# A change to a kernel

A Trainium2 kernel in raw Bass. Each change is traced through the code before it is run; then its result is given, and at the end why.

## The inputs

From the reference program:

~~~python
kernel_name = 'mk_lm_tower_d1_tok_ids1024_r4_df337a'
~~~

The reference program's inputs, by name, type and shape:

~~~text
x: int32 [8, 512]
L0_tok_weight: float32 [8000, 256]
L0_attn_w_aq: float32 [256, 8, 128]
L0_attn_w_ak: float32 [256, 8, 128]
L0_attn_w_av: float32 [256, 8, 128]
L0_attn_w_ao: float32 [8, 128, 256]
L0_ffn_Wr: float32 [256, 8]
L0_ffn_W1: float32 [8, 256, 1024]
L0_ffn_b1: float32 [8, 1024]
L0_ffn_W2: float32 [8, 1024, 256]
L0_ffn_b2: float32 [8, 256]
~~~

## The kernel

This version passes the check below. Parts that the changes do not touch are left out, as marked.

~~~python
import concourse.bass as bass
from concourse import mybir
from concourse.alu_op_type import AluOpType as ALU
from contextlib import ExitStack
F32 = mybir.dt.float32
F32R = mybir.dt.float32r
BF16 = mybir.dt.bfloat16
I32 = mybir.dt.int32
ACT = mybir.ActivationFunctionType
AX = mybir.AxisListType
P = 128
B, T, M = 8, 512, 256
H, D = 8, 128
VOCAB = 8000
N = B * T
TB = T // P
KT = M // P
NB = N // P
E, DI, TOPK = 8, 1024, 1024
EPS = 1e-5
ROWS = [(3, 0, 0, 0), (2, 1, 0, 512), (0, 1, 384, 896), (1, 0, 0, 1024)]
# ... lines 22 to 28 left out
def build_attention(nc, a, ident, h2, x2, wr, shared):
    ctx = ExitStack()
    with ctx:
        def sb(name, shape, dt=F32):
            return ctx.enter_context(nc.sbuf_tensor(name, shape, dt))
        def sem(name):
            return ctx.enter_context(nc.semaphore(name))
# ... lines 36 to 41 left out
        neg_half = sb("neg_half", [P, TB])
# ... lines 43 to 46 left out
        stats = sb("stats", [P, TB, 6])
        mean_var = sb("mean_var", [P, TB, 2])
        rstd = sb("rstd", [P, TB])
# ... lines 50 to 52 left out
        xT = [sb(f"xT_{p}", [P, KT, T], F32R) for p in ("hi", "lo")]
# ... lines 54 to 75 left out
        block = ctx.enter_context(nc.Block())
        def after(eng, name, count):
            if isinstance(count, int) and count <= 0:
                return
            eng.wait_ge(s[name], count)
# ... lines 81 to 94 left out
        def _(sp):
            sp.dma_start(ids[:], a["ids"][0]).then_inc(s["ids_in"], 16)
            sp.dma_start(wraw["q"], wsrc["q"]).then_inc(s["wq_in"], 16)
            sp.dma_start(ident[:], a["ident"][:, :]).then_inc(s["tables_in"], 16)
            sp.dma_start(mask_f, a["mask"][:, :]).then_inc(s["tables_in"], 16)
            sp.dma_start(rope_k[:], a["rope"][:, :, :]).then_inc(s["tables_in"], 16)
            sp.wait_ge(s["emb_in"], 16 * TB)
            for k in "kv":
                sp.dma_start(wraw[k], wsrc[k]).then_inc(s[f"w{k}_in"], 16)
            sp.dma_start(wraw_o, a["wo"].rearrange("h d m -> d h m")).then_inc(s["wo_in"], 16)
            sp.dma_start(wr[:], a["wr"].rearrange("(t p) e -> p t e", p=P))\
                .then_inc(s["wr_in"], 16)
            def store_h2(b):
                after(sp, "r_evac", b + 1)
                sp.dma_start(out_b[:, bass.ds(b * TB, TB), :], h2[:]).then_inc(s["h2_out"], 16)
            def store_x2(b):
                after(sp, "x2_ready", TB * (b + 1))
                sp.dma_start(rows_b[:, bass.ds(b * TB, TB), 0:M], x2[:, bass.ds(b * TB, TB), :])\
                    .then_inc(s["x2_out"], 16)
            def body(b, slots, ok):
                if not (isinstance(b, int) and b == 0):
                    store_h2(b - 1)
                after(sp, "r_evac", b)
                after(sp, "emb_in", (b + 1) * 16 * TB)
                sp.dma_start(emb_res[:], emb[:]).then_inc(s["res_in"], 16)
                if len(slots) == H:
                    sp.dma_start(ids[:], a["ids"][b + 1]).then_inc(s["ids_in"], 16)
                if not (isinstance(b, int) and b == 0):
                    store_x2(b - 1)
            batches(sp, body)
            store_h2(B - 1)
        @block.gpsimd
        def _(pool):
# ... lines 128 to 153 left out
            def norm(b, h, ks):
                alone(pool)
                for k in ks:
                    ib, _, _, col = ROWS[k]
# ... lines 158 to 160 left out
            def add(b, h, x):
# ... lines 162 to 165 left out
            def low(b, h, x):
# ... lines 167 to 169 left out
                nc.gpsimd.tensor_tensor(out[1][:, h % 2, :], cos[:], out[0][:, h % 2, :].bitcast(F32),
                                        ALU.subtract).then_inc(s[f"{x}_lo"], 1)
# ... lines 172 to 200 left out
        def _(act):
            def hi_of(out, in_, name):
                nc.scalar.activation(out, in_, ACT.Copy).then_inc(s[name], 1)
            act.wait_ge(s["tables_in"], 48)
            nc.scalar.activation(ident_bf[:], ident[:], ACT.Copy).then_inc(s["w_hi"], 1)
            nc.scalar.activation(mask_bf[:], mask_f, ACT.Copy).then_inc(s["w_hi"], 1)
# ... lines 207 to 212 left out
            def exp(b, h, k):
# ... lines 214 to 218 left out
                nc.scalar.activation(prob[:, h % 2, col:col + w], s_ps[bk][:, pc:pc + w], ACT.Exp,
                                     bias=row_min[:, h % 2, k:k + 1], scale=-1.0,
                                     accum_out=row_sum[:, h % 2, k:k + 1]).then_inc(s["exp_done"], 1)
# ... lines 222 to 280 left out
        def _(dve):
# ... lines 282 to 284 left out
            def stats_of(b, blocks):
                after(dve, "emb_in", (b + 1) * 16 * TB)
                for tb in blocks:
                    nc.vector.bn_stats(stats[:, tb, :], emb[:, tb, :]).then_inc(s["stats_done"], 1)
# ... lines 289 to 322 left out
            def minimum(b, h, k):
                n = b * H + h
                ib, bk, pc, _ = ROWS[k]
                nc.vector.tensor_reduce(row_min[:, h % 2, k:k + 1], s_ps[bk][:, pc:pc + (ib + 1) * P],
                                        AX.X, ALU.min).then_inc(s["s_min"], 1)
# ... lines 328 to 351 left out
            def normalise2(b, blocks):
# ... lines 353 to 355 left out
                for tb in blocks:
                    nc.vector.tensor_scalar(
                        x2[:, bass.ds(b * TB + tb, 1), :].rearrange("p o m -> p (o m)"),
                        h2[:, tb, :], mean_var2[:, tb, 0:1], rstd2[:, tb:tb + 1],
                        ALU.subtract, ALU.mult).then_inc(s["x2_ready"], 1)
# ... lines 361 to 435 left out
        def _(pe):
# ... lines 437 to 465 left out
            def values(b, h, i):
# ... lines 467 to 469 left out
                products(proj_ps[i][:], [([t[:, kt, jb * P:(jb + 1) * P] for t in xT],
                                          [w[:, kt, g * 512:(g + 1) * 512] for w in w_qkv["v"]])
                                         for kt in range(KT)]).then_inc(s["v_proj"], 1)
            def scores(b, h, ks):
                n = b * H + h
                for k in ks:
                    ib, bk, pc, _ = ROWS[k]
# ... lines 477 to 568 left out
            batches(pe, body)
LIST_A = 32
CH = TOPK // P
# ... lines 572 to 733 stand in the diff
        iota_i = sb("iota_i", [P, LIST_A], I32)
        iota32 = sb("iota32", [P, LIST_A], BF16)
        blk_i = sb("blk_i", [P, NB], I32)
        blk_no = sb("blk_no", [P, NB], BF16)
        tok_i = sb("tok_i", [P, 1], I32)
        tok_no = sb("tok_no", [P, 1])
# ... lines 740 to 743 left out
        tokens = [sb(f"tokens{e}", [P, CH], I32) for e in range(E)]
        raw1, raw2 = sb("raw1", [P, KT, DI]), sb("raw2", [P, DT, M])
        w1 = [[sb(f"w1_{i}{p}", [P, KT, DI], F32R) for p in ("hi", "lo")] for i in range(2)]
        w2 = [[sb(f"w2_{i}{p}", [P, DT, M], F32R) for p in ("hi", "lo")] for i in range(2)]
# ... lines 748 to 755 stand in the diff
        hT = [sb(f"hT_{p}", [P, 4, HALF], F32R) for p in ("hi", "lo")]
        y = [sb(f"y{i}", [P, TB, M]) for i in range(2)]
# ... lines 758 to 765 stand in the diff
        def after(eng, name, count):
            if isinstance(count, int) and count <= 0:
                return
            eng.wait_ge(s[name], count)
        def alone(eng):
# ... lines 771 to 777 stand in the diff
                body(e, e % 2, e + 1 < E, e + 2 < E)
        def wide(x):
# ... lines 780 to 813 stand in the diff
                after(pool, "gate_ready", e - 1)
                alone(pool)
                for c in range(CH):
# ... lines 817 to 819 left out
            def add(e, i, half):
# ... lines 821 to 824 left out
                for c in range(TB):
                    nc.gpsimd.tensor_scalar(y[half][:, c, :], y[half][:, c, :],
                                            gate[i][:, TB * half + c:TB * half + c + 1], 1.0,
                                            ALU.mult, ALU.mult).then_inc(s["y_gated"], 1)
# ... lines 829 to 831 left out
                for c in range(TB):
                    after(pool, "y_gated", TB * u + c + 1)
                    alone(pool)
                    pool.indirect_dma_start(a["out"][:, :],
                                            bass.IndirectOffsetOnAxis(
                                                tokens[e][:, TB * half + c:TB * half + c + 1], 0),
# ... lines 838 to 843 stand in the diff
                if e > 0:
                    add(e - 1, 1 - i, 1)
                if more2:
# ... lines 847 to 851 left out
        def _(dve):
            step = [0]
            def chained(ins):
# ... lines 855 to 940 stand in the diff
                def spread(x):
                    return x[:, bass.ds(e, 1), :].rearrange("p o b -> p (o b)").unsqueeze(2)\
                        .to_broadcast([P, NB, LIST_A])
                nc.vector.tensor_tensor(hot_a[:], spread(at_a), wide_iota, ALU.is_equal)
                nc.vector.tensor_tensor(hot_b[:, :, 0, :], spread(at_b), wide_iota, ALU.is_equal)\
                    .then_inc(s["l_chain"], 1)
                dve.wait_ge(s["l_chain"], e * 3 + (chain0 + 1))
                nc.vector.tensor_scalar(hot_b[:, :, 1, :], hot_b[:, :, 0, :], tok_no[:, 0:1], None,
                                        ALU.mult)
                nc.vector.tensor_tensor(hot_b[:, :, 2, :], hot_b[:, :, 0, :],
                                        blk_no[:].unsqueeze(2).to_broadcast([P, NB, LIST_A]),
                                        ALU.mult).then_inc(s["hot_ready"], 1)
            def write_list(e, i):
                after(dve, "listed", e + 1)
                nc.vector.tensor_copy(list_tok[:], l_ps[0:LIST_A, 0:LIST_A]).then_inc(s["l_chain"], 1)
                dve.wait_ge(s["l_chain"], e * 3 + (chain0 + 2))
                nc.vector.scalar_tensor_tensor(list_f[:], l_ps[0:LIST_A, LIST_A:2 * LIST_A], float(P),
                                               list_tok[:], ALU.mult, ALU.add)\
                    .then_inc(s["l_chain"], 1)
                dve.wait_ge(s["l_chain"], e * 3 + (chain0 + 3))
# ... lines 961 to 964 left out
                last.then_inc(s["tok_ready"], 1)
            def low(out, in_, hi, name):
                nc.vector.tensor_tensor(out, in_, hi.bitcast(F32), ALU.subtract)\
# ... lines 968 to 974 stand in the diff
                after(dve, "h_hi", STEPS * (e - 1))
                nc.vector.tensor_scalar(b1_e[i][:], b1[:, bass.ds(e * DT, DT)], 1.0, None, ALU.mult)\
                    .then_inc(s["b1_ready"], 1)
            def gates(e, i):
# ... lines 979 to 981 left out
                nc.vector.tensor_scalar(gate[i][:],
                                        got[i][:, :, bass.ds(e + M, 1)].rearrange("p c o -> p (c o)"),
                                        1.0, None, ALU.mult).then_inc(s["gate_ready"], 1)
            def xt_low(e, i, f):
                g, kt = divmod(f, 2)
                after(dve, "e_xt_hi", 4 * e + f + 1)
                cols = slice(g * HALF, (g + 1) * HALF)
                low(xT[i][1][:, kt, cols], x_ps[:], xT[i][0][:, kt, cols], "e_xt_lo")
# ... lines 990 to 995 stand in the diff
                        y[half][:, 2 * k:2 * k + 2, :],
# ... lines 997 to 1010 stand in the diff
                for t in range(STEPS):
                    k = e * STEPS + t
                    if more and t >= 12:
# ... lines 1014 to 1040 left out
        def _(act):
            def hi_of(out, in_, name):
                nc.scalar.activation(out, in_, ACT.Copy).then_inc(s[name], 1)
            def split_weights(e, i, which):
                raw, w = ((raw1, w1), (raw2, w2))[which]
                after(act, "raw_in", 32 * (e + 1))
                after(act, "down_done", STEPS * (e - 1))
                hi_of(w[i][0][:], raw[:], "w_hi2")
            def xt_high(e, i, f):
                g, kt = divmod(f, 2)
# ... lines 1051 to 1058 stand in the diff
                after(act, "b1_ready", e + 2)
                for t in range(STEPS):
                    k = e * STEPS + t
                    if more and t >= 12:
                        xt_high(e + 1, 1 - i, t - 12)
                    if isinstance(e, int) and e == 0 and t in (3, 4):
                        xt_high(0, 0, t - 1)
                    bias = b1_e[i][:, t % DT:t % DT + 1]
                    after(act, "up_done", k + 1)
                    after(act, "h_lo", k - 1)
                    nc.scalar.activation(hid[:, t % 2, :], up_ps[t % 2][:], ACT.Gelu, bias=bias)
                    after(act, "down_done", k - (RING - 1))
                    nc.scalar.activation(hT[0][:, t % RING, :], up_ps[t % 2][:], ACT.Gelu,
                                         bias=bias).then_inc(s["h_hi"], 1)
                    if more:
                        if t in (5, 7):
                            split_weights(e + 1, 1 - i, (t - 5) // 2)
            experts(act, body)
# ... lines 1077 to 1105 stand in the diff
                for t in range(NB):
                    last = nc.tensor.matmul(l_ps[0:LIST_A, 0:2 * LIST_A], hot_a[:, t, :],
                                            hot_b[:, t, 1:3, :].rearrange("p k b -> p (k b)"),
                                            start=t == 0, stop=t == NB - 1)
                last.then_inc(s["listed"], 1)
            def turn(e, i, f):
                g, kt = divmod(f, 2)
# ... lines 1113 to 1117 left out
                last.then_inc(s["e_xt_tr"], 1)
            def up(e, i, t):
                k = e * STEPS + t
                half, dt = divmod(t, DT)
# ... lines 1122 to 1128 left out
                last.then_inc(s["up_done"], 1)
            def down(e, i, t):
                k = e * STEPS + t
                half, dt = divmod(t, DT)
# ... lines 1133 to 1142 left out
                last.then_inc(s["down_done"], 1)
# ... lines 1144 to 1168 left out
def build(nc, a):
    ctx = ExitStack()
    with ctx:
        def sb(name, shape):
            return ctx.enter_context(nc.sbuf_tensor(name, shape, F32))
        score, score_rows = sb("score", [P, E, NB]), sb("score_rows", [P, NB, E])
        ident = sb("ident", [P, P])
        shared = {n: ctx.enter_context(nc.semaphore(n))
                  for n in "wr_in x2_ready h2_out x2_out score_out".split()}
# ... lines 1178 to 1185 stand in the diff
    import concourse.bacc as bacc
    from concourse.bass_utils import run_bass_kernel_spmd
    half = D // 2
    freqs = np.power(np.float32(10000.0), -np.arange(half, dtype=np.float32) / np.float32(half))
# ... lines 1190 to 1210 left out
    a["rows"] = nc.dram_tensor("routed_rows", (N, ROW), F32, kind="Internal").ap()
# ... lines 1212 to 1214 left out
~~~

## The check

Each version is built for the chip and then run in the instruction-level simulator with its race detector on. The run must end, and the outputs must be finite and agree with the reference within bounds. A version can fail by a data race, a semaphore race, a deadlock, NaN or inf, wrong values, a read of memory that it has not written, or a refusal by the build. The simulator fills memory that was never written with NaN and refuses most reads of bytes that still belong to an earlier tile.

## Change 1, to the kernel above

~~~diff
--- before.py
+++ after.py
@@ -572,162 +572,43 @@
 HALF = 512
 DT = DI // P
 ROW = M + E
-def build_router(nc, a, ident, h2, x2, wr, score, score_rows, shared):
-    ctx = ExitStack()
-    with ctx:
-        def sb(name, shape, dt=F32):
-            return ctx.enter_context(nc.sbuf_tensor(name, shape, dt))
-        NG = NB // TB
-        xT = sb("r_xT", [P, 2, KT, TB * P])
-        lT = sb("r_lT", [E, 2, TB * P])
-        top = sb("r_top", [P, NB])
-        total = sb("r_total", [P, NB])
-        logit = sb("r_logit", [P, NB, E])
-        stats, mean_var = sb("r_stats", [P, TB, 6]), sb("r_mean_var", [P, TB, 2])
-        rstd, neg_half = sb("r_rstd", [P, TB]), sb("r_neg_half", [P, TB])
-        x_ps = [[ctx.enter_context(nc.psum_tensor(f"rx{i}{kt}", [P, TB * P], F32))
-                 for kt in range(KT)] for i in range(2)]
-        lT_ps = [ctx.enter_context(nc.psum_tensor(f"r_lT_ps{i}", [E, TB * P], F32))
-                 for i in range(2)]
-        l_ps = ctx.enter_context(nc.psum_tensor("r_logits", [P, NB, E], F32))
-        names = "r_tr r_copy0 r_copy1 r_logitsT r_lT r_logits_done r_step r_exp r_score r_const r_aggr r_eps r_rstd".split()
-        s = {n: ctx.enter_context(nc.semaphore(n)) for n in names} | shared
-        block = ctx.enter_context(nc.Block())
-        @block.sync
-        def _(sp):
-            sp.wait_ge(s["x2_ready"], NB)
-            sp.dma_start(a["rows"].rearrange("(b p) m -> p b m", p=P)[:, NB - TB:NB, 0:M],
-                         x2[:, NB - TB:NB, :]).then_inc(s["x2_out"], 16)
-            sp.wait_ge(s["r_score"], 1)
-            sp.dma_start(a["rows"].rearrange("(b p) m -> p b m", p=P)[:, :, M:ROW],
-                         score_rows[:]).then_inc(s["score_out"], 16)
-            sp.wait_ge(s["h2_out"], 16 * B)
-            sp.wait_ge(s["x2_out"], 16 * B)
-        @block.gpsimd
-        def _(pool):
-            nc.gpsimd.memset(neg_half[:], -0.5).then_inc(s["r_const"], 1)
-            pool.wait_ge(s["r_const"], 1)
-            pool.wait_ge(s["r_aggr"], 1)
-            nc.gpsimd.tensor_scalar(rstd[:], mean_var[:, :, 1], EPS, None, ALU.add)\
-                .then_inc(s["r_eps"], 1)
-            pool.wait_ge(s["r_eps"], 1)
-            nc.gpsimd.tensor_tensor(rstd[:], rstd[:], neg_half[:], ALU.pow)\
-                .then_inc(s["r_rstd"], 1)
-        @block.vector
-        def _(dve):
-            step = [0]
-            def chained(ins):
-                step[0] += 1
-                ins.then_inc(s["r_step"], 1)
-                dve.wait_ge(s["r_step"], step[0])
-            def copy_half(g):
-                dve.wait_ge(s["r_tr"], 2 * g + 2)
-                if g >= 2:
-                    dve.wait_ge(s["r_logitsT"], g - 1)
-                nc.vector.tensor_copy(xT[:, g % 2, 1, :], x_ps[g % 2][1][:])\
-                    .then_inc(s["r_copy1"], 1)
-            for tb in range(TB):
-                last = nc.vector.bn_stats(stats[:, tb, :], h2[:, tb, :])
-            chained(last)
-            for tb in range(TB):
-                last = nc.vector.bn_aggr(mean_var[:, tb, :], stats[:, tb, :])
-            last.then_inc(s["r_aggr"], 1)
-            for g in range(2):
-                copy_half(g)
-            dve.wait_ge(s["r_rstd"], 1)
-            for tb in range(TB):
-                nc.vector.tensor_scalar(x2[:, NB - TB + tb, :], h2[:, tb, :], mean_var[:, tb, 0:1],
-                                        rstd[:, tb:tb + 1], ALU.subtract, ALU.mult)\
-                    .then_inc(s["x2_ready"], 1)
-            for g in range(2, NG):
-                copy_half(g)
-            dve.wait_ge(s["r_logits_done"], NG)
-            chained(nc.vector.tensor_reduce(top[:], l_ps[:], AX.X, ALU.max))
-            nc.vector.tensor_tensor(logit[:], l_ps[:], top[:].unsqueeze(2).to_broadcast([P, NB, E]),
-                                    ALU.subtract).then_inc(s["r_exp"], 1)
-            dve.wait_ge(s["r_exp"], 2)
-            chained(nc.vector.tensor_reduce(total[:], logit[:], AX.X, ALU.add))
-            chained(nc.vector.reciprocal(total[:], total[:]))
-            nc.vector.tensor_tensor(score_rows[:], logit[:],
-                                    total[:].unsqueeze(2).to_broadcast([P, NB, E]), ALU.mult)\
-                .then_inc(s["r_score"], 1)
-            nc.vector.tensor_tensor(score[:].rearrange("p e b -> p b e"), logit[:],
-                                    total[:].unsqueeze(2).to_broadcast([P, NB, E]), ALU.mult)\
-                .then_inc(s["r_score"], 1)
-        @block.scalar
-        def _(act):
-            for g in range(NG + 1):
-                if g < NG:
-                    act.wait_ge(s["r_tr"], 2 * g + 1)
-                    if g >= 2:
-                        act.wait_ge(s["r_logitsT"], g - 1)
-                    nc.scalar.activation(xT[:, g % 2, 0, :], x_ps[g % 2][0][:], ACT.Copy)\
-                        .then_inc(s["r_copy0"], 1)
-                if g >= 1:
-                    u = g - 1
-                    act.wait_ge(s["r_logitsT"], u + 1)
-                    if u >= 2:
-                        act.wait_ge(s["r_logits_done"], u - 1)
-                    nc.scalar.activation(lT[:, u % 2, :], lT_ps[u % 2][:], ACT.Copy)\
-                        .then_inc(s["r_lT"], 1)
-            act.wait_ge(s["r_exp"], 1)
-            nc.scalar.activation(logit[:], logit[:], ACT.Exp).then_inc(s["r_exp"], 1)
-        @block.tensor
-        def _(pe):
-            pe.wait_ge(s["wr_in"], 16)
-            for g in range(NG + 2):
-                if g < NG:
-                    pe.wait_ge(s["x2_ready"], TB * (g + 1))
-                    for kt in range(KT):
-                        if g >= 2:
-                            pe.wait_ge(s[f"r_copy{kt}"], g - 1)
-                        for tb in range(TB):
-                            last = nc.tensor.transpose(x_ps[g % 2][kt][:, tb * P:(tb + 1) * P],
-                                                       x2[:, TB * g + tb, kt * P:(kt + 1) * P],
-                                                       ident[:])
-                        last.then_inc(s["r_tr"], 1)
-                if 1 <= g <= NG:
-                    u = g - 1
-                    if u >= 2:
-                        pe.wait_ge(s["r_lT"], u - 1)
-                    for kt in range(KT):
-                        pe.wait_ge(s[f"r_copy{kt}"], u + 1)
-                        last = nc.tensor.matmul(lT_ps[u % 2][:], wr[:, kt, :], xT[:, u % 2, kt, :],
-                                                start=kt == 0, stop=kt == KT - 1)
-                    last.then_inc(s["r_logitsT"], 1)
-                if g >= 2:
-                    u = g - 2
-                    pe.wait_ge(s["r_lT"], u + 1)
-                    for tb in range(TB):
-                        last = nc.tensor.transpose(l_ps[:, TB * u + tb, :],
-                                                   lT[:, u % 2, tb * P:(tb + 1) * P],
-                                                   ident[0:E, 0:E])
-                    last.then_inc(s["r_logits_done"], 1)
-def build_experts(nc, a, ident, score, shared):
+def build_middle(nc, a, ident, h2, x2, wr, score, score_rows, shared):
     ctx = ExitStack()
     with ctx:
         def sb(name, shape, dt=F32):
             return ctx.enter_context(nc.sbuf_tensor(name, shape, dt))
         def ps(name, shape=(P, 512)):
             return ctx.enter_context(nc.psum_tensor(name, list(shape), F32))
+        NG = NB // TB
+        EB = NB // 16
+        top, total_e = sb("r_top", [P, NB]), sb("r_total", [P, NB])
+        logit = sb("r_logit", [P, NB, E])
+        stats, mean_var = sb("r_stats", [P, TB, 6]), sb("r_mean_var", [P, TB, 2])
+        rstd, neg_half = sb("r_rstd", [P, TB]), sb("r_neg_half", [P, TB])
         groups_f, groups = sb("groups_f", [P, 2, P]), sb("groups", [P, 2, P], BF16)
-        EH = 2
-        scoreT = sb("scoreT", [P, EH, P])
-        least = sb("least", [P, EH], I32)
-        step_bits = sb("step_bits", [P, 3, EH], I32)
-        step_f = sb("step_f", [P, EH])
-        cand = sb("cand", [P, 3, EH], I32)
-        hits = sb("hits", [P, 3, EH, P], BF16)
-        count_bf = sb("count_bf", [P, 3, EH], BF16)
-        enough = sb("enough", [P, 3, EH])
-        steps = sb("steps", [P, EH])
-        steps_i = sb("steps_i", [P, EH], I32)
-        above, equal = sb("above", [P, EH, P]), sb("equal", [P, EH, P])
-        chosen = sb("chosen", [P, EH, P])
-        need = sb("need", [P, EH])
-        base = sb("base", [P, EH])
-        rank = sb("rank", [P, EH, P])
-        all_ones = sb("all_ones", [P, P])
+        expert_i, expert_f = sb("expert_i", [P, E, P // E], I32), sb("expert_f", [P, P])
+        own_i, own_f = sb("own_i", [P, 1], I32), sb("own_f", [P, 1])
+        x2_flat = x2[:].rearrange("p b m -> p (b m)")
+        taken = [0]
+        def from_x2(size):
+            taken[0] += size
+            return x2_flat[:, taken[0] - size:taken[0]]
+        scoreT = sb("scoreT", [P, 2 * P])
+        least = sb("least", [P, 1], I32)
+        ITERATIONS = 15
+        step_bits = sb("step_bits", [P, ITERATIONS, 3], I32)
+        cand = sb("cand", [P, 3], I32)
+        hits = sb("hits", [P, 3, 2 * P], BF16)
+        count_bf = sb("count_bf", [P, 3], BF16)
+        enough = sb("enough", [P, 3])
+        steps = sb("steps", [P, 1])
+        steps_i = sb("steps_i", [P, 1], I32)
+        above, equal = from_x2(2 * P), from_x2(2 * P)
+        chosen = from_x2(2 * P)
+        need = sb("need", [P, 1])
+        base = sb("base", [P, 1])
+        rank = sb("rank", [P, 2, P])
+        all_ones = sb("all_ones", [P, 2 * P])
         place = sb("place", [P, E, NB], I32)
         place_a, place_b = sb("place_a", [P, E, NB], I32), sb("place_b", [P, E, NB], I32)
         at_a, at_b = sb("at_a", [P, E, NB], BF16), sb("at_b", [P, E, NB], BF16)
@@ -748,8 +629,8 @@
         b1_rows = sb("b1_rows", [E * DT, P])
         b1 = sb("b1", [P, E * DT])
         b1_e = [sb(f"b1_e{i}", [P, DT]) for i in range(2)]
-        b2 = sb("b2", [P, E, M])
-        got = [sb(f"got{i}", [P, CH, ROW]) for i in range(2)]
+        b2 = from_x2(E * M).rearrange("p (e m) -> p e m", m=M)
+        got = [from_x2(CH * ROW).rearrange("p (c m) -> p c m", m=ROW) for i in range(2)]
         gate = [sb(f"gate{i}", [P, CH]) for i in range(2)]
         xT = [[sb(f"e_xT{i}{p}", [P, KT, TOPK], F32R) for p in ("hi", "lo")] for i in range(2)]
         hid = sb("hid", [P, 2, HALF])
@@ -758,8 +639,14 @@
         up_ps = [ps("up0"), ps("up1")]
         y_ps = [[ps("y00"), ps("y01")], [ps("y10"), ps("y11")]]
         x_ps, l_ps = ps("x_ps"), ps("l_ps")
-        names = """c_in b2_in c_const c_step counted totalled marked ranked turned b1_tr b1_ready
-            raw_in w_hi2 w_lo2 up_done down_done h_hi h_lo e_xt_tr e_xt_hi e_xt_lo hot_ready listed
+        r_xT = [y[i][:].rearrange("p (k t) m -> p k (t m)", k=KT) for i in range(2)]
+        r_lT = [hid[0:E, i, :] for i in range(2)]
+        r_x_ps = y_ps
+        r_lT_ps = [up_ps[i][0:E, :] for i in range(2)]
+        r_l_ps = l_ps[:, 0:NB * E].rearrange("p (b e) -> p b e", e=E)
+        names = """r_tr r_copy0 r_copy1 r_logitsT r_lT r_logits_done r_step r_exp r_score r_const r_aggr r_eps
+            r_rstd c_in b2_in c_const c_step c_groups s_step counted totalled marked ranked turned b1_tr b1_ready
+            w_hi0 raw_in w_hi2 w_lo2 up_done down_done h_hi h_lo e_xt_tr e_xt_hi e_xt_lo hot_ready listed
             tok_ready rows_in00 rows_in01 rows_in10 rows_in11 gate_ready y_b2 y_gated added0 added1 l_chain e_apart""".split()
         s = {n: ctx.enter_context(nc.semaphore(n)) for n in names} | shared
         block = ctx.enter_context(nc.Block())
@@ -771,7 +658,6 @@
             eng.sem_inc(s["e_apart"], 1)
         STEPS = 2 * DT
         RING = 4
-        ITERATIONS = 15
         LAG = 2
         def experts(eng, body):
             for e in range(E):
@@ -780,34 +666,53 @@
             return x.unsqueeze(2).to_broadcast([P, E, NB])
         @block.sync
         def _(sp):
-            sp.dma_start(groups_f[:], a["groups"][:, :, :]).then_inc(s["c_in"], 16)
-            sp.dma_start(b1_rows[:], a["b1"].rearrange("e (t p) -> (e t) p", p=P))\
-                .then_inc(s["c_in"], 16)
-            sp.dma_start(b2[:], a["b2"].rearrange("(o e) m -> o e m", o=1).to_broadcast([P, E, M]))\
-                .then_inc(s["b2_in"], 16)
             def load(e):
                 after(sp, "w_lo2", 2 * e)
                 sp.dma_start(raw1[:], a["w1"][e].rearrange("(t p) n -> p t n", p=P))\
                     .then_inc(s["raw_in"], 16)
                 sp.dma_start(raw2[:], a["w2"][e].rearrange("(t p) m -> p t m", p=P))\
                     .then_inc(s["raw_in"], 16)
+            sp.dma_start(groups_f[:], a["groups"][:, :, :]).then_inc(s["c_in"], 16)
+            sp.dma_start(b1_rows[:], a["b1"].rearrange("e (t p) -> (e t) p", p=P))\
+                .then_inc(s["c_in"], 16)
             load(0)
+            sp.wait_ge(s["x2_ready"], NB)
+            sp.dma_start(a["rows"].rearrange("(b p) m -> p b m", p=P)[:, NB - TB:NB, 0:M],
+                         x2[:, NB - TB:NB, :]).then_inc(s["x2_out"], 16)
+            sp.wait_ge(s["r_score"], 1)
+            sp.dma_start(a["rows"].rearrange("(b p) m -> p b m", p=P)[:, :, M:ROW],
+                         score_rows[:]).then_inc(s["score_out"], 16)
+            sp.wait_ge(s["r_tr"], 2 * NG)
+            sp.wait_ge(s["x2_out"], 16 * B)
+            sp.dma_start(b2, a["b2"].rearrange("(o e) m -> o e m", o=1).to_broadcast([P, E, M]))\
+                .then_inc(s["b2_in"], 16)
             experts(sp, lambda e, i, more, more2: load(e + 1) if more else None)
             for half in range(2):
                 sp.wait_ge(s[f"added{half}"], 16 * TB * E)
         @block.gpsimd
         def _(pool):
+            nc.gpsimd.memset(neg_half[:], -0.5).then_inc(s["r_const"], 1)
+            nc.gpsimd.iota(expert_i[:], [[1, E], [0, P // E]], base=0, channel_multiplier=0)\
+                .then_inc(s["c_const"], 1)
+            nc.gpsimd.iota(tok_i[:], [[1, 1]], base=0, channel_multiplier=1)\
+                .then_inc(s["c_const"], 1)
+            pool.wait_ge(s["r_const"], 1)
+            pool.wait_ge(s["r_aggr"], 1)
+            nc.gpsimd.tensor_scalar(rstd[:], mean_var[:, :, 1], EPS, None, ALU.add)\
+                .then_inc(s["r_eps"], 1)
+            pool.wait_ge(s["r_eps"], 1)
+            nc.gpsimd.tensor_tensor(rstd[:], rstd[:], neg_half[:], ALU.pow)\
+                .then_inc(s["r_rstd"], 1)
             nc.gpsimd.iota(iota_i[:], [[1, LIST_A]], base=0, channel_multiplier=0)\
                 .then_inc(s["c_const"], 1)
             nc.gpsimd.iota(blk_i[:], [[1, NB]], base=0, channel_multiplier=0)\
                 .then_inc(s["c_const"], 1)
-            nc.gpsimd.iota(tok_i[:], [[1, 1]], base=0, channel_multiplier=1)\
-                .then_inc(s["c_const"], 1)
             nc.gpsimd.memset(all_ones[:], 1.0).then_inc(s["c_const"], 1)
             nc.gpsimd.memset(least[:], 0).then_inc(s["c_const"], 1)
-            nc.gpsimd.memset(step_f[:], float(1 << 28)).then_inc(s["c_const"], 1)
-            for k in range(3):
-                nc.gpsimd.memset(step_bits[:, k, :], (k + 1) << 28).then_inc(s["c_const"], 1)
+            for r in range(ITERATIONS):
+                for k in range(3):
+                    nc.gpsimd.memset(step_bits[:, r, k:k + 1], (k + 1) << (28 - 2 * r))\
+                        .then_inc(s["c_const"], 1)
             def gather(e, i):
                 after(pool, "tok_ready", e + 1)
                 after(pool, "e_xt_tr", 4 * (e - 1))
@@ -838,6 +743,8 @@
                                             y[half][:, c, :], None, compute_op=ALU.add)\
                         .then_inc(s[f"added{half}"], 16)
             pool.wait_ge(s["score_out"], 16)
+            pool.wait_ge(s["h2_out"], 16 * B)
+            pool.wait_ge(s["x2_out"], 16 * B)
             gather(0, 0)
             gather(1, 1)
             def body(e, i, more, more2):
@@ -855,86 +762,130 @@
                 step[0] += 1
                 ins.then_inc(s["c_step"], 1)
                 dve.wait_ge(s["c_step"], step[0])
-            dve.wait_ge(s["c_const"], 9)
-            nc.vector.tensor_copy(iota32[:], iota_i[:]).then_inc(s["l_chain"], 1)
-            nc.vector.tensor_copy(blk_no[:], blk_i[:])
-            chained(nc.vector.tensor_copy(tok_no[:], tok_i[:]))
+            def copy_half(g):
+                dve.wait_ge(s["r_tr"], 2 * g + 2)
+                if g >= 2:
+                    dve.wait_ge(s["r_logitsT"], g - 1)
+                nc.vector.tensor_copy(r_xT[g % 2][:, 1, :], r_x_ps[g % 2][1][:])\
+                    .then_inc(s["r_copy1"], 1)
+            def first_low(which, half):
+                raw, w = ((raw1, w1), (raw2, w2))[which]
+                n = (KT, DT)[which] // 2
+                rows = slice(half * n, (half + 1) * n)
+                dve.wait_ge(s["w_hi0"], 2 * which + half + 1)
+                last = nc.vector.tensor_tensor(w[0][1][:, rows, :], raw[:, rows, :],
+                                               w[0][0][:, rows, :].bitcast(F32), ALU.subtract)
+                if half:
+                    last.then_inc(s["w_lo2"], 1)
+            for tb in range(TB):
+                last = nc.vector.bn_stats(stats[:, tb, :], h2[:, tb, :])
+            chained(last)
+            for tb in range(TB):
+                last = nc.vector.bn_aggr(mean_var[:, tb, :], stats[:, tb, :])
+            last.then_inc(s["r_aggr"], 1)
+            for g in range(2):
+                copy_half(g)
+            dve.wait_ge(s["r_rstd"], 1)
+            for tb in range(TB):
+                nc.vector.tensor_scalar(x2[:, NB - TB + tb, :], h2[:, tb, :], mean_var[:, tb, 0:1],
+                                        rstd[:, tb:tb + 1], ALU.subtract, ALU.mult)\
+                    .then_inc(s["x2_ready"], 1)
+            for g in range(2, NG):
+                copy_half(g)
+                if g == 2:
+                    dve.wait_ge(s["c_in"], 32)
+                    dve.wait_ge(s["c_const"], 2)
+                    nc.vector.tensor_scalar(own_i[:], tok_i[:], 4, None, ALU.logical_shift_right)
+                    nc.vector.tensor_copy(tok_no[:], tok_i[:])
+                    chained(nc.vector.tensor_copy(expert_f[:],
+                                                  expert_i[:].rearrange("p e j -> p (e j)")))
+                    chained(nc.vector.tensor_copy(own_f[:], own_i[:]))
+                    chained(nc.vector.tensor_scalar(expert_f[:], expert_f[:], own_f[:, 0:1], None,
+                                                    ALU.is_equal))
+                    nc.vector.tensor_copy(groups[:, 0, :], expert_f[:])
+                    nc.vector.tensor_tensor(groups[:, 1, :], expert_f[:], groups_f[:, 1, :], ALU.mult)\
+                        .then_inc(s["c_groups"], 1)
+                if g == 3:
+                    dve.wait_ge(s["b1_tr"], 1)
+                    nc.vector.tensor_copy(b1[:], x_ps[:, 0:E * DT]).then_inc(s["b1_ready"], 1)
+                if g == 4:
+                    dve.wait_ge(s["c_const"], 6 + 3 * ITERATIONS)
+                    nc.vector.tensor_copy(iota32[:], iota_i[:])
+                    chained(nc.vector.tensor_copy(blk_no[:], blk_i[:]))
+                if g >= 4:
+                    first_low((g - 4) // 2, g % 2)
+            dve.wait_ge(s["r_logits_done"], NG)
+            chained(nc.vector.tensor_reduce(top[:], r_l_ps, AX.X, ALU.max))
+            nc.vector.tensor_tensor(logit[:], r_l_ps, top[:].unsqueeze(2).to_broadcast([P, NB, E]),
+                                    ALU.subtract).then_inc(s["r_exp"], 1)
+            dve.wait_ge(s["r_exp"], 2)
+            chained(nc.vector.tensor_reduce(total_e[:], logit[:], AX.X, ALU.add))
+            chained(nc.vector.reciprocal(total_e[:], total_e[:]))
+            nc.vector.tensor_tensor(score[:].rearrange("p e b -> p b e"), logit[:],
+                                    total_e[:].unsqueeze(2).to_broadcast([P, NB, E]), ALU.mult)\
+                .then_inc(s["r_score"], 1)
+            nc.vector.tensor_tensor(score_rows[:], logit[:],
+                                    total_e[:].unsqueeze(2).to_broadcast([P, NB, E]), ALU.mult)\
+                .then_inc(s["r_score"], 1)
             dve.wait_ge(s["turned"], 1)
-            nc.vector.tensor_copy(scoreT[:].rearrange("p g t -> p (g t)"), x_ps[:, 0:EH * P])
-            dve.wait_ge(s["c_in"], 32)
-            chained(nc.vector.tensor_copy(groups[:], groups_f[:]))
-            dve.wait_ge(s["b1_tr"], 1)
-            nc.vector.tensor_copy(b1[:], l_ps[:, 0:E * DT]).then_inc(s["b1_ready"], 1)
-            with dve.Fori(0, ITERATIONS) as r:
-                dve.wait_ge(s["l_chain"], r * 4 + 1)
-                nc.vector.tensor_tensor(cand[:], step_bits[:],
-                                        least[:].unsqueeze(1).to_broadcast([P, 3, EH]),
-                                        ALU.bitwise_or).then_inc(s["l_chain"], 1)
-                dve.wait_ge(s["l_chain"], r * 4 + 2)
-                with nc.allow_low_precision(reason="counts up to 128 are exact in bfloat16"):
+            nc.vector.tensor_copy(scoreT[:], x_ps[:, 0:2 * P]).then_inc(s["s_step"], 1)
+            for r in range(ITERATIONS):
+                dve.wait_ge(s["s_step"], 4 * r + 1)
+                nc.vector.tensor_tensor(cand[:], step_bits[:, r, :], least[:].to_broadcast([P, 3]),
+                                        ALU.bitwise_or).then_inc(s["s_step"], 1)
+                dve.wait_ge(s["s_step"], 4 * r + 2)
+                with nc.allow_low_precision(reason="counts up to 256 are exact in bfloat16"):
                     for k in range(3):
-                        for g in range(EH):
-                            last = nc.vector.tensor_scalar(
-                                hits[:, k, g, :], scoreT[:, g, :],
-                                cand[:, k, g:g + 1].bitcast(F32), None, ALU.is_ge, ALU.add,
-                                accum_out=count_bf[:, k, g:g + 1])
+                        last = nc.vector.tensor_scalar(hits[:, k, :], scoreT[:],
+                                                       cand[:, k:k + 1].bitcast(F32), None,
+                                                       ALU.is_ge, ALU.add,
+                                                       accum_out=count_bf[:, k:k + 1])
                 last.then_inc(s["counted"], 1)
-                nc.vector.tensor_scalar(step_bits[:], step_bits[:], 2, None,
-                                        ALU.logical_shift_right)
                 dve.wait_ge(s["totalled"], r + 1)
-                for g in range(EH):
-                    last = nc.vector.tensor_scalar(
-                        enough[:, :, g], l_ps[:, 0:3 * EH].rearrange("p (k g) -> p k g", g=EH)[:, :, g],
-                        float(TOPK), None, ALU.is_ge, ALU.add, accum_out=steps[:, g:g + 1])
-                last.then_inc(s["l_chain"], 1)
-                dve.wait_ge(s["l_chain"], r * 4 + 3)
-                nc.vector.tensor_tensor(steps_i[:], steps[:], step_f[:], ALU.mult)\
-                    .then_inc(s["l_chain"], 1)
-                dve.wait_ge(s["l_chain"], r * 4 + 4)
-                nc.vector.tensor_scalar(step_f[:], step_f[:], 0.25, None, ALU.mult)
+                nc.vector.tensor_scalar(enough[:], l_ps[:, 0:3], float(TOPK), None, ALU.is_ge, ALU.add,
+                                        accum_out=steps[:]).then_inc(s["s_step"], 1)
+                dve.wait_ge(s["s_step"], 4 * r + 3)
+                nc.vector.tensor_scalar(steps_i[:], steps[:], float(1 << (28 - 2 * r)), None, ALU.mult)\
+                    .then_inc(s["s_step"], 1)
+                dve.wait_ge(s["s_step"], 4 * r + 4)
                 nc.vector.tensor_tensor(least[:], least[:], steps_i[:], ALU.bitwise_or)\
-                    .then_inc(s["l_chain"], 1)
-            dve.wait_ge(s["l_chain"], ITERATIONS * 4 + 1)
+                    .then_inc(s["s_step"], 1)
+            dve.wait_ge(s["s_step"], 4 * ITERATIONS + 1)
+            dve.wait_ge(s["x2_out"], 16 * B)
             def mark(out, op):
-                with nc.allow_low_precision(reason="counts up to 128 are exact in bfloat16"):
-                    for g in range(EH):
-                        last = nc.vector.tensor_scalar(out[:, g, :], scoreT[:, g, :],
-                                                       least[:, g:g + 1].bitcast(F32), None,
-                                                       op, ALU.add, accum_out=count_bf[:, 0, g:g + 1])
-                return last
+                with nc.allow_low_precision(reason="counts up to 256 are exact in bfloat16"):
+                    return nc.vector.tensor_scalar(out, scoreT[:], least[:, 0:1].bitcast(F32), None,
+                                                   op, ALU.add, accum_out=count_bf[:, 0:1])
             def ranks(marks, k):
                 dve.wait_ge(s["ranked"], k)
-                chained(nc.vector.tensor_copy(base[:], l_ps[:, 0:EH]))
-                for g in range(EH):
-                    last = nc.vector.tensor_tensor_scan(rank[:, g, :], all_ones[:], marks[:, g, :],
-                                                        base[:, g:g + 1], ALU.mult, ALU.add)
-                chained(last)
+                chained(nc.vector.tensor_copy(base[:], l_ps[:, 0:1]))
+                chained(nc.vector.tensor_tensor_scan(rank[:].rearrange("p c t -> p (c t)"), all_ones[:],
+                                                     marks, base[:, 0:1], ALU.mult, ALU.add))
+            flat_rank = rank[:].rearrange("p c t -> p (c t)")
             mark(above, ALU.is_gt).then_inc(s["counted"], 1)
             dve.wait_ge(s["totalled"], ITERATIONS + 1)
-            chained(nc.vector.tensor_scalar(need[:], l_ps[:, 0:EH], -1.0, float(TOPK),
+            chained(nc.vector.tensor_scalar(need[:], l_ps[:, 0:1], -1.0, float(TOPK),
                                             ALU.mult, ALU.add))
             mark(equal, ALU.is_equal).then_inc(s["marked"], 1)
             ranks(equal, 1)
-            for g in range(EH):
-                last = nc.vector.scalar_tensor_tensor(chosen[:, g, :], rank[:, g, :],
-                                                      need[:, g:g + 1], equal[:, g, :],
-                                                      ALU.is_le, ALU.mult)
-            chained(last)
-            chained(nc.vector.tensor_tensor(chosen[:], chosen[:], above[:], ALU.add))
-            with nc.allow_low_precision(reason="counts up to 128 are exact in bfloat16"):
-                nc.vector.tensor_reduce(count_bf[:, 0, :], chosen[:], AX.X, ALU.add)\
+            chained(nc.vector.scalar_tensor_tensor(chosen, flat_rank, need[:, 0:1], equal,
+                                                   ALU.is_le, ALU.mult))
+            chained(nc.vector.tensor_tensor(chosen, chosen, above, ALU.add))
+            with nc.allow_low_precision(reason="counts up to 256 are exact in bfloat16"):
+                nc.vector.tensor_reduce(count_bf[:, 0:1], chosen, AX.X, ALU.add)\
                     .then_inc(s["marked"], 1)
             ranks(chosen, 2)
-            nc.vector.scalar_tensor_tensor(rank[:], chosen[:], -4.0 * TOPK, rank[:],
+            nc.vector.scalar_tensor_tensor(flat_rank, chosen, -4.0 * TOPK, flat_rank,
                                            ALU.mult, ALU.add).then_inc(s["marked"], 1)
             dve.wait_ge(s["turned"], 2)
-            chained(nc.vector.tensor_scalar(place[:].rearrange("p e b -> p (e b)"),
-                                            x_ps[:, 0:E * NB], 4.0 * TOPK - 1.0, None, ALU.add))
+            chained(nc.vector.tensor_scalar(place[:].rearrange("p e (b c) -> p c e b", c=2),
+                                            x_ps[:, 0:E * NB].rearrange("p (c e b) -> p c e b", c=2, e=E),
+                                            4.0 * TOPK - 1.0, None, ALU.add))
             chained(nc.vector.tensor_scalar(place_a[:], place[:], 5, None, ALU.logical_shift_right))
             chained(nc.vector.tensor_scalar(place_b[:], place[:], LIST_A - 1, None, ALU.bitwise_and))
             nc.vector.tensor_copy(at_a[:], place_a[:])
             chained(nc.vector.tensor_copy(at_b[:], place_b[:]))
-            chain0 = ITERATIONS * 4 + 1
+            chain0 = 0
             def one_hots(e):
                 after(dve, "listed", e)
                 wide_iota = iota32[:].unsqueeze(1).to_broadcast([P, NB, LIST_A])
@@ -968,7 +919,7 @@
                     .then_inc(s[name], 1)
             def split_weights(e, i, which):
                 raw, w = ((raw1, w1), (raw2, w2))[which]
-                after(dve, "w_hi2", 2 * e + which + 1)
+                after(dve, "w_hi2", 2 * (e - 1) + which + 1)
                 low(w[i][1][:], raw[:], w[i][0][:], "w_lo2")
             def first_bias(e, i):
                 after(dve, "b1_ready", e + 1)
@@ -990,6 +941,7 @@
             def results(e, half):
                 u = 2 * e + half
                 after(dve, "down_done", DT * (u + 1))
+                dve.wait_ge(s["b2_in"], 16)
                 after(dve, f"added{half}", 16 * TB * e)
                 for k in range(2):
                     nc.vector.tensor_tensor(
@@ -997,14 +949,11 @@
                         y_ps[half][k][:].rearrange("p (c m) -> p c m", m=M),
                         b2[:, bass.ds(e, 1), :].to_broadcast([P, 2, M]), ALU.add)\
                         .then_inc(s["y_b2"], 1)
-            dve.wait_ge(s["b2_in"], 16)
             one_hots(0)
             write_list(0, 0)
             first_bias(0, 0)
             one_hots(1)
             write_list(1, 1)
-            split_weights(0, 0, 0)
-            split_weights(0, 0, 1)
             for f in range(2):
                 xt_low(0, 0, f)
             def body(e, i, more, more2):
@@ -1051,8 +1000,30 @@
                 after(act, "e_xt_tr", 4 * e + f + 1)
                 after(act, "up_done", STEPS * (e - 1))
                 hi_of(xT[i][0][:, kt, g * HALF:(g + 1) * HALF], x_ps[:], "e_xt_hi")
-            split_weights(0, 0, 0)
-            split_weights(0, 0, 1)
+            def first_high(which, half):
+                raw, w = ((raw1, w1), (raw2, w2))[which]
+                n = (KT, DT)[which] // 2
+                rows = slice(half * n, (half + 1) * n)
+                act.wait_ge(s["raw_in"], 32)
+                hi_of(w[0][0][:, rows, :], raw[:, rows, :], "w_hi0")
+            for g in range(NG + 1):
+                if g < NG:
+                    act.wait_ge(s["r_tr"], 2 * g + 1)
+                    if g >= 2:
+                        act.wait_ge(s["r_logitsT"], g - 1)
+                    nc.scalar.activation(r_xT[g % 2][:, 0, :], r_x_ps[g % 2][0][:], ACT.Copy)\
+                        .then_inc(s["r_copy0"], 1)
+                if g >= 1:
+                    u = g - 1
+                    act.wait_ge(s["r_logitsT"], u + 1)
+                    if u >= 2:
+                        act.wait_ge(s["r_logits_done"], u - 1)
+                    nc.scalar.activation(r_lT[u % 2], r_lT_ps[u % 2], ACT.Copy)\
+                        .then_inc(s["r_lT"], 1)
+                if 3 <= g < 7:
+                    first_high((g - 3) // 2, (g - 3) % 2)
+            act.wait_ge(s["r_exp"], 1)
+            nc.scalar.activation(logit[:], logit[:], ACT.Exp).then_inc(s["r_exp"], 1)
             for f in range(2):
                 xt_high(0, 0, f)
             def body(e, i, more, more2):
@@ -1077,29 +1048,64 @@
         @block.tensor
         def _(pe):
             PARTS = [(0, 0), (0, 1), (1, 0)]
-            def turn_halves(out, in_):
-                for g in range(EH):
-                    last = nc.tensor.transpose(out[:, g * P:(g + 1) * P], in_[:, g, :], ident[:])
+            def turn_score():
+                for c in range(2):
+                    last = nc.tensor.transpose(x_ps[:, c * P:(c + 1) * P],
+                                               score[:].rearrange("p e (b c) -> p c (e b)", c=2)[:, c, :],
+                                               ident[:])
                 last.then_inc(s["turned"], 1)
-            def total(which, out):
-                return nc.tensor.matmul(out, groups[:, which, :],
-                                        count_bf[:].rearrange("p k g -> p (k g)")
-                                        [:, 0:out.shape[1]], start=True, stop=True)
-            turn_halves(x_ps, score[:].rearrange("p (g e) b -> p g (e b)", g=EH))
-            pe.wait_ge(s["c_in"], 32)
-            nc.tensor.transpose(l_ps[:, 0:E * DT], b1_rows[:], ident[0:E * DT, 0:E * DT])\
-                .then_inc(s["b1_tr"], 1)
+            def total(which, n):
+                return nc.tensor.matmul(l_ps[:, 0:n], groups[:, which, :], count_bf[:, 0:n],
+                                        start=True, stop=True)
+            pe.wait_ge(s["wr_in"], 16)
+            for g in range(NG + 2):
+                if g < NG:
+                    pe.wait_ge(s["x2_ready"], TB * (g + 1))
+                    for kt in range(KT):
+                        if g >= 2:
+                            pe.wait_ge(s[f"r_copy{kt}"], g - 1)
+                        for tb in range(TB):
+                            last = nc.tensor.transpose(r_x_ps[g % 2][kt][:, tb * P:(tb + 1) * P],
+                                                       x2[:, TB * g + tb, kt * P:(kt + 1) * P],
+                                                       ident[:])
+                        last.then_inc(s["r_tr"], 1)
+                if 1 <= g <= NG:
+                    u = g - 1
+                    if u >= 2:
+                        pe.wait_ge(s["r_lT"], u - 1)
+                    for kt in range(KT):
+                        pe.wait_ge(s[f"r_copy{kt}"], u + 1)
+                        last = nc.tensor.matmul(r_lT_ps[u % 2], wr[:, kt, :], r_xT[u % 2][:, kt, :],
+                                                start=kt == 0, stop=kt == KT - 1)
+                    last.then_inc(s["r_logitsT"], 1)
+                if g >= 2:
+                    u = g - 2
+                    pe.wait_ge(s["r_lT"], u + 1)
+                    for tb in range(TB):
+                        last = nc.tensor.transpose(r_l_ps[:, TB * u + tb, :],
+                                                   r_lT[u % 2][:, tb * P:(tb + 1) * P],
+                                                   ident[0:E, 0:E])
+                    last.then_inc(s["r_logits_done"], 1)
+                if g == 3:
+                    pe.wait_ge(s["c_in"], 32)
+                    nc.tensor.transpose(x_ps[:, 0:E * DT], b1_rows[:], ident[0:E * DT, 0:E * DT])\
+                        .then_inc(s["b1_tr"], 1)
             pe.wait_ge(s["b1_ready"], 1)
-            with pe.Fori(0, ITERATIONS) as r:
+            pe.wait_ge(s["r_score"], 1)
+            turn_score()
+            pe.wait_ge(s["c_groups"], 1)
+            for r in range(ITERATIONS):
                 pe.wait_ge(s["counted"], r + 1)
-                total(0, l_ps[:, 0:3 * EH]).then_inc(s["totalled"], 1)
+                total(0, 3).then_inc(s["totalled"], 1)
             pe.wait_ge(s["counted"], ITERATIONS + 1)
-            total(0, l_ps[:, 0:EH]).then_inc(s["totalled"], 1)
+            total(0, 1).then_inc(s["totalled"], 1)
             for k in range(2):
                 pe.wait_ge(s["marked"], k + 1)
-                total(1, l_ps[:, 0:EH]).then_inc(s["ranked"], 1)
+                total(1, 1).then_inc(s["ranked"], 1)
             pe.wait_ge(s["marked"], 3)
-            turn_halves(x_ps, rank)
+            for c in range(2):
+                last = nc.tensor.transpose(x_ps[:, c * P:(c + 1) * P], rank[:, c, :], ident[:])
+            last.then_inc(s["turned"], 1)
             def write_list(e):
                 after(pe, "hot_ready", e + 1)
                 after(pe, "tok_ready", e)
@@ -1178,8 +1184,7 @@
         with (nc.sbuf_tensor("x2", [P, NB, M], F32) as x2, nc.sbuf_tensor("h2", [P, TB, M], F32) as h2,
               nc.sbuf_tensor("wr", [P, KT, E], F32) as wr):
             build_attention(nc, a, ident, h2, x2, wr, shared)
-            build_router(nc, a, ident, h2, x2, wr, score, score_rows, shared)
-        build_experts(nc, a, ident, score, shared)
+            build_middle(nc, a, ident, h2, x2, wr, score, score_rows, shared)
 def kernel(x, L0_tok_weight, L0_attn_w_aq, L0_attn_w_ak, L0_attn_w_av, L0_attn_w_ao,
            L0_ffn_Wr, L0_ffn_W1, L0_ffn_b1, L0_ffn_W2, L0_ffn_b2):
     import numpy as np
~~~

### Trace

1. The diff, hunk by hunk.
 - Router and experts merge into `build_middle`. `from_x2` carves `above`, `equal`, `chosen`, `b2` and `got` out of `x2`. The search loop becomes 15 unrolled rounds on 256 columns per partition.
 - `r_xT` aliases `y`, `r_lT` aliases `hid`, and the router PSUM aliases `y_ps`, `up_ps` and `l_ps`. New semaphores are `c_groups`, `s_step` and `w_hi0`.
 - SP: one stream now holds weights load 0, the last x2 store, the score_rows store and the b2 load.
 - Pool: the rstd work comes first, then constants; gathers wait also on `h2_out` and `x2_out`.
 - DVE: router code gains group masks, the b1 copy and `first_low`. The two score products change places. `split_weights` waits one expert less.
 - ACT: `first_high` in the router loop. PE: router loop, b1 transpose at g == 3, then turns and totals.
 - `build` calls `build_middle` inside the scope of `x2`, `h2` and `wr`.

2. PSUM. up0, up1, y00, y01, y10, y11, x_ps, l_ps make 8 banks of 2 KiB, which fills PSUM exactly. `r_l_ps` takes 256 fp32 of `l_ps`, and b1 takes 64 columns of `x_ps`.

3. SBUF space, in bytes per partition. Outer tensors: 1024 + 1024 + 512 + 32768 + 4096 + 64 = 39488. raw, w, b1_rows, b1, b1_e, gate, xT, hid, hT, y: 16384 + 65536 + 512 + 256 + 64 + 64 + 32768 + 4096 + 16384 + 8192 = 144256. Router smalls are 1440 and the groups and expert tensors 2568. Search buffers take about 4850, place and at 4096, iotas about 392. The one-hot and list tensors, partly left out, come to about 8.8 KB by their use. The sum is near 205900, against about 208 KiB. It fits by about 7 KB.

4. The `x2` carve. `x2` holds 32 × 256 = 8192 floats. Three marks end at 768, b2 at 2816, got at 2816 + 2 × 2112 = 7040. All is in bounds and stays below block 28, which starts at 7168.

5. Can a carved buffer overwrite x2 before its readers finish? DVE writes `above` after `dve.wait_ge(s["x2_out"], 16 * B)` (7 stores in attention plus one here = 128), and after `r_logits_done` = 8, which PE reaches after all x2 transposes. SP loads b2 after `r_tr` = 16 and `x2_out` = 128. Pool's gathers follow `score_out` and `x2_out`; `score_out` itself follows the logits. `results` reads b2 after `dve.wait_ge(s["b2_in"], 16)`. These lines hold.

6. Do the interleaved router waits form a cycle? Trips g = 0 and 1: PE needs x2_ready 4 and 8, given by attention's 28. DVE copies its half of both groups, then waits `r_rstd`; Pool needs only `r_aggr`, already given. At g = 2 DVE waits `c_const` 2, whose two iotas come before Pool's rstd work. At g = 3 DVE waits `b1_tr`. PE issues that after matmul u = 2 (copies of g = 2 done) and after l_ps turn u = 1 (ACT r_lT 2), so it is reachable. At g = 4 DVE waits `w_hi0` 1, which ACT issues at its g = 3 after `r_logitsT` 3. At g = 7 it needs 4, from ACT's g = 6 with `r_logitsT` 6; PE needs the copies of group 5 and ACT's `r_lT` 4 for that. PE's g = 7 needs x2_ready 32, written before DVE's g = 2. No cycle.

7. Constant counts. Pool gives 2 + 2 (iota_i, blk_i) + 2 (all_ones, least) + 45 = 51, and DVE waits `6 + 3 * ITERATIONS` = 51. The largest memset is 3 << 28 = 805306368, which fits int32.

8. Search chain. The scoreT copy makes s_step 1. Round r waits 4r+1, raises to 4r+2 (cand), 4r+3 (enough), 4r+4 (steps_i), 4r+5 (least). After 15 rounds it is 61 = 4 × 15 + 1. PE's `counted` runs 1..15, then 16 for `above`, and `totalled` matches. Counts to 256 are exact in bf16. Row e·16 + b of the turned scores belongs to expert p >> 4, matching `own_i`.

9. Weights. `first_low` increments `w_lo2` once per `which`, so twice, and load(1) waits 2. `w_hi2` now starts with expert 1, and DVE waits 2(e−1)+which+1 = 1, 2. The waits of `up` are left out of the print. `l_chain` starts at 0, and one_hots(0) gives 1 and waits 1; this agrees with `chain0 = 0`.

10. The score products. Who reads each, and at which count? The removed DVE code wrote `score_rows[:]` first (r_score 1) and `score[:]` second (r_score 2). The new code writes `nc.vector.tensor_tensor(score[:].rearrange("p e b -> p b e"), ...)` first, giving 1, and `nc.vector.tensor_tensor(score_rows[:], ...)` second, giving 2. PE does `pe.wait_ge(s["r_score"], 1)` and reads `score`, which is correct for the new order.

11. SP still does `sp.wait_ge(s["r_score"], 1)` and then issues `sp.dma_start(a["rows"]...[:, :, M:ROW], score_rows[:])`. At value 1 only `score` is complete, and the `score_rows` product is just starting on DVE. Does another wait order it? SP's earlier waits are `w_lo2` at count 0 (skipped) and `x2_ready` 32, both before the softmax. Neither covers the second product. The Trainium skill's architecture page says engines run in parallel and only semaphores order them, so DVE's queue order gives SP nothing. The DMA read of `score_rows` and the DVE write of it are unordered.

12. Could the values still come right? The DMA takes on the order of a microsecond before its first byte, while the product covers 256 elements, so the data may well be written in time. The missing order remains whatever the timing. `score_rows` has no earlier writer in the printed lines, so a read that came early would find unwritten bytes.

13. Remaining aliases. `y` as `r_xT` is read by PE matmuls before logits end, and `results` writes it long after. `hid` as `r_lT` is read by PE before `up_done`, which ACT waits for before writing. These close.

14. Weighing. Counts, space and aliases hold. The one open place is SP's wait for r_score 1 ahead of a buffer published at 2, present on every schedule. The forecast is that the race detector reports the `score_rows` write against the DMA's read; an uninitialised read is the less likely form of the same fault.

Verdict before the run: it fails with a data race (chance of passing: 5 in 100).

### Result

The version failed with a data race.

~~~text
RaceCondition: Single-core race (core 0)
READ(score_rows) without proper synchronization with prior op WRITE(score_rows) which is DVE instruction #1344, but this READ is only synchronized with DVE instructions through #1343. The current op is SDMA packets on HWDGE queue of SP (qSPDynamicHW) engines 0,1,2,3,4,5,6,7,8,9,10,11,12,13,14,15 (#44 on engine 0).
Prior Instruction I-5888 : DVE TensorTensor out=[dt.float32@score_rows_set:[[256, 128], [1, 256]]] in=[dt.float32@r_logit_set:[[256, 128], [1, 256]], dt.float32@r_total_set:[[32, 128], [1, 32], [0, 8]]] op=AluOpType.mult  update:S[r_score]++1
Current Instruction I-5059 :  SP DMACopy wait:S[r_score]>=1 out=[dt.float32@routed_rows_set+256:[[264, 128], [33792, 32], [1, 8]]] in=[dt.float32@score_rows_set:[[256, 128], [8, 32], [1, 8]]] queue=qSPDynamicHW mode=Copy oob_is_err=True cce_op=AluOpType.bypass single_packet=False ant_dge_precooked=True  update:S[score_out]+=16
~~~

## Trying a fix

Steps 10 and 11 found this fault. DVE TensorTensor #1344 writes `score_rows` and raises `r_score` to 2, while SP's DMACopy waits only for `r_score` >= 1, which covers DVE through #1343. SP must wait for 2; PE's wait for 1 still suits `score`.

~~~diff
--- before.py
+++ after.py
@@ -680,5 +680,5 @@
             sp.dma_start(a["rows"].rearrange("(b p) m -> p b m", p=P)[:, NB - TB:NB, 0:M],
                          x2[:, NB - TB:NB, :]).then_inc(s["x2_out"], 16)
-            sp.wait_ge(s["r_score"], 1)
+            sp.wait_ge(s["r_score"], 2)
             sp.dma_start(a["rows"].rearrange("(b p) m -> p b m", p=P)[:, :, M:ROW],
                          score_rows[:]).then_inc(s["score_out"], 16)
~~~

Only the two products raise `r_score`, so a count of 2 is reached and puts the `score_rows` write before the DMA. Neither product waits for SP, so no cycle arises, and the early turn of `score` on PE is kept. Pool's gathers follow `score_out` and so inherit the order. The remaining risk is a second fault hidden by this early one, in the aliased buffers or the weight waits in left-out lines; the trace found none. Chance of passing: 87 in 100.

The patched version passed the check.

The run confirms that `r_score` 2 orders the `score_rows` write before SP's DMA, and shows no second fault in the simulator; the patched version was not run on a chip. The patch cures the fault. SP no longer issues that DMA beside the second product, and PE keeps its early start on `score`. The try says that neither product waits for SP. On DVE both products do stand behind waits on SP's DMAs, `c_in` directly and `raw_in` through ACT's `w_hi0`, but SP issues those DMAs before its wait for `r_score`, so there is still no cycle. Putting the products back in their old order, with PE waiting for 2, would also order the read, but PE's turn of `score` would then wait for both products.

## Why change 1 failed

The deciding rule is the Trainium skill's, from its architecture page: engines run in parallel and synchronise only through semaphores. Before the change, count 1 protected SP's read because `score_rows` was the first product.

A chip has no ordering here either: an early DMA read would put stale bytes into the score columns of `routed_rows`, from which the gates are taken. The DMA's start-up latency would likely hide this; not run.

The trace in hindsight. The forecast was right. Steps 10 and 11 decided it, and both hold. Step 1 is wrong in one detail: it puts Pool's rstd work before the constants, but the `neg_half` memset and the iotas of `expert_i` and `tok_i` come before it. Step 6 has the iotas right, and nothing rests on the slip. The sums recount: 39488, 144256, 7040 floats, 51 constants, 61 for `s_step`. Step 3 estimates the partly unprinted one-hot and list tensors, and step 9 leaves `up`'s waits open. Step 12's timing is a guess that no run settles. The patched version differs from the failing one only in the repaired wait, so its pass settles the doubts about waits and aliases for the simulator only.

To carry over. When a change reorders two instructions that increment the same semaphore, recheck each waiter's count against the buffer it reads. A count that once meant that buffer may now publish only the other one.
